# A change to a kernel

A Trainium2 kernel in raw Bass. Each change is traced through the code before it is run; then its result is given, and at the end why.

## The inputs

The reference program's inputs, by name, type and shape:

~~~text
L0_attn_x: float32 [4, 1024, 128]
L0_attn_slope_rate: float32 [8, 1, 1]
L0_attn_qkvu_w: float32 [512, 128]
L0_attn_qkvu_b: float32 [512]
L0_attn_out_w: float32 [128, 128]
L0_attn_out_b: float32 [128]
L0_attn_theta: float32 [8, 1, 16]
L0_ffn_wqkv: float32 [2, 128, 1536]
L0_ffn_q_scale: float32 [2, 64]
L0_ffn_k_scale: float32 [2, 64]
L0_ffn_wo: float32 [2, 512, 128]
L0_ffn_ln_g: float32 [2, 128]
L0_ffn_ln_b: float32 [2, 128]
L0_ffn_w1: float32 [2, 128, 682]
L0_ffn_b1: float32 [2, 682]
L0_ffn_w2: float32 [2, 341, 128]
L0_ffn_b2: float32 [2, 128]
L1_attn_wave_w: float32 [16, 128]
L1_attn_wave_b: float32 [16]
L1_attn_kernel_w: float32 [512, 128]
L1_attn_kernel_b: float32 [512]
L1_attn_out_w: float32 [128, 128]
L1_ffn_gate_w: float32 [128, 8]
L1_ffn_gate_b: float32 [8]
L1_ffn_w1: float32 [8, 128, 128]
L1_ffn_b1: float32 [8, 128]
L1_ffn_w2: float32 [8, 128, 128]
L1_ffn_b2: float32 [8, 128]
L1_ffn_w3: float32 [8, 128, 128]
L1_ffn_b3: float32 [8, 128]
~~~

## The kernel

This version passes the check below. Parts that the changes do not touch are left out, as marked.

~~~python
import math
from contextlib import ExitStack
import concourse.bass as bass
from concourse import mybir
F32 = mybir.dt.float32
BF16 = mybir.dt.bfloat16
I32 = mybir.dt.int32
U32 = mybir.dt.uint32
ALU = mybir.AluOpType
ACT = mybir.ActivationFunctionType
AXX = mybir.AxisListType.X
P = 128
B, N, D = 4, 1024, 128
T = N // P
BLK = 512
J = N // BLK
TB = BLK // P
LN_EPS = 1e-5
H, HD = 8, 16
G = 2
RMS_EPS = 1e-6
TWO_PI_HI, TWO_PI_MID, TWO_PI_LO = 6.28125, 0.0019350051879882812, 3.0199159819e-07
PI_IN = 3.1415925
ROUND = 12582912.0
LAYERS, HB, DH, WIN = 2, 8, 64, 64
INNER = HB * DH
PAIRS = HB // 2
HID = int(D * 4 * 2 / 3)
FB = -(-HID // P)
FW = [min(P, HID - P * i) for i in range(FB)]
HALF = P // 2
MASKED = -1e30
S, KS = 33, 64
CW = 2 * H + H * S
SC = 3
NCH = S // SC
CHUNKS = T * NCH
BCH = TB * NCH
GB = 7
LAG = 2
HALF_TABLE = 2 * NCH - 1
E_ = 8
EARLY = B - 1
def ap3(tensor_ap, dims):
    return bass.AP(tensor=tensor_ap.tensor, offset=tensor_ap.offset, ap=[tensor_ap.ap[0]] + [list(d) for d in dims])
def plan(steps):
    where, nxt, turns = {}, {}, {}
    for part_, b, what, *a in steps:
        for key, pool in KEYS[part_][what](*a):
            i = nxt.get(pool, 0)
            bank = pool[i % len(pool)]
            nxt[pool] = i + 1
            where[(b, *key)] = (bank, turns.get(bank, 0))
            turns[bank] = turns.get(bank, 0) + 1
    return where, turns
PROJ, SCORE, TURN, CB = ("pa", "c1", "pb"), ("sc",), ("ta", "tb"), ("c0", "c1")
FIRST_AT = (0.0, 27.61, 55.22, 82.83)
SECOND_AT = (0.0, 27.61, 55.22, 82.75)
TAIL_AT = 23.47
KIND = (0, 1, 1, 2)
TILE_AT = (
# ... lines 62 to 65 left out
OPENING_AT = (
# ... lines 67 to 70 left out
DENSE_AT = (
# ... lines 72 to 75 left out
HEAD_AT = (
# ... lines 77 to 80 left out
CHUNK = (0, 8, 9, 30, 45, 60, 75, 88)
CHUNK_AT = (
    (19.58, 21.76, 23.03, 28.75, 33.26, 37.55, 41.3, 45.64),
    (19.61, 21.7, 23.03, 28.75, 33.26, 37.54, 41.32, 45.64),
    (19.61, 21.73, 22.85, 28.57, 32.94, 37.47, 41.22, 45.56),
)
X_AHEAD = (0, 4)
FOLD_AT = -1.85
SUM_LAG = 0.43
AT = {
    "pe": {"dense": 0.01, "proj": -2.08, "P": 1.06, "O": 1.24, "turn": -0.54, "v": -0.28, "oT": 1.72, "opening": -0.14, "S": -0.14, "wo": 1.91},
    "act": {"dense": 0.12, "P": 1.12, "rn": -1.72, "X": 0.41, "turn": -0.44, "v": -0.17, "oT": 1.81, "opening": -0.06, "proj": -2.05},
    "dve": {"proj": -1.98, "O": 1.2, "rn": -1.73, "rot": -1.34, "wo": 1.8, "opening": -0.1, "R": 0.75, "S": -0.02, "dense": -0.03},
}
NORMS = (0, 1, 2, 3, 4, 6, 5, 7)
def norm_steps(m):
    return [("mean", m), ("var", m)]
def feed_forward_steps(l, j):
    return norm_steps(2 + 2 * l + j) + [("ff", l, j, f) for f in range(FB)] + [("down", l, j)]
def opening_steps():
    steps = [("zero",), ("xT",)] + [("kq", i) for i in range(2 * J * G)] + [("vu",), ("kt",), ("u",), ("KV",), ("E", 0), ("E", 1), ("heads", 0), ("E", 2), ("heads", 1)]
    steps += [("square", 0), ("E", 3), ("heads", 2), ("rms", 0), ("heads", 3), ("y", 0), ("square", 1), ("ao", 0), ("rms", 1), ("mean", 0), ("y", 1), ("var", 0), ("ao", 1)]
    return steps + [("mean", 1), ("shift", 0, 0), ("var", 1), ("shift", 0, 1)]
def first_times(e, b):
    at = AT[e]
    out = [(time + at["opening"], step) for time, step in zip(OPENING_AT[KIND[b]], opening_steps())]
    if b == 0 and e in ("pe", "dve"):
        out.append((FOLD_AT, ("fold",)))
    for l in range(LAYERS):
        for what, phase in at.items():
            if what not in ("wo", "opening", "dense"):
                out += [(TILE_AT[KIND[b]][T * l + t] + phase, (what, l, t)) for t in range(T)]
        for j in range(J):
            if e != "act":
                out.append((TILE_AT[KIND[b]][T * l + TB * j + TB - 1] + at["wo"], ("wo", l, j)))
            steps = feed_forward_steps(l, j)
            if l == LAYERS - 1:
                steps += norm_steps(6 + j)
            out += [(time + at["dense"], step) for time, step in zip(DENSE_AT[KIND[b]][J * l + j], steps)]
            if l == 0:
                out.append((out[-1][0] + 0.1, ("shift", 1, j)))
    return out
def chunk_time(b, n):
    k = max(i for i in range(len(CHUNK) - 1) if n >= CHUNK[i])
    at = CHUNK_AT[KIND[b]]
    return at[k] + (at[k + 1] - at[k]) * (n - CHUNK[k]) / (CHUNK[k + 1] - CHUNK[k])
def second_times(b):
    lag = {"acc": SUM_LAG, "cT": SUM_LAG + 0.05, "co": SUM_LAG + 0.1}
    out = []
    for j in range(J):
        out += list(zip(HEAD_AT[KIND[b]][j], second_head(j)))
    out.append((HEAD_AT[KIND[b]][0][-1], ("w", 0)))
    for what, *a in second_steps()[HEAD:]:
        if what not in ("x2t", "wk", "pos"):
            out.append((chunk_time(b, when(what, *a)) + lag.get(what, 0), (what, *a)))
    return out
def schedule(e):
    out = []
    for b in range(B):
        out += [(FIRST_AT[b] + time, ("first", b, *step)) for time, step in first_times(e, b)]
        out += [(SECOND_AT[b] + time, ("second", b, *step)) for time, step in second_times(b) if b < B - 1 or time < TAIL_AT]
    return [step for _, step in sorted(out, key=lambda x: x[0])] + tail_steps()
def when(what, *a):
    if what == "w":
        return NCH * (a[0] - 1) + NCH // 2
    return BCH * (a[0] + 1) - 1 if what in ("cT", "co") else a[0]
def second_head(j):
    return [("x2t", j)] + [("wk", t) for t in range(TB * j, TB * (j + 1))] + [("pos", j)]
def second_steps():
    steps = second_head(0) + [("w", 0)]
    for n in range(CHUNKS + LAG):
        if n < CHUNKS:
            steps.append(("g", n))
            if n % NCH == NCH // 2 and n // NCH + 1 < T:
                steps.append(("w", n // NCH + 1))
        if n >= LAG:
            steps.append(("acc", n - LAG))
            if (n - LAG + 1) % BCH == 0:
                j = (n - LAG) // BCH
                steps += [("cT", j), ("co", j)]
        if n == HALF_TABLE - GB:
            steps += second_head(1)
    return steps
HEAD = 2 + TB + 1
OUT_A = (T, T, T, TB)
POS, POS_IDX = 11, 8
CLEAR = 14
GATING_0 = (1, 3, 12)
GATING_AT = (16, 18, 22, 24, 30, 36, 50)
QE = E_ * EARLY * J
QL = QE + E_
QA = QL + E_
def expert_part(q):
    if q < QE:
        m, k = divmod(q, E_ * J)
        return k // J, m, k % J
    return (q - QE) % E_, EARLY, (q - QE) // E_
def gating_steps(m):
    return [("x3T", m, j) for j in range(J)] + [("lg", m, j) for j in range(J)] + [("soft", m), ("rank", m), ("iT", m)]
def moe_steps(q0, q1, stages):
    out = []
    for q in range(q0, q1 + max(stages.values())):
        for what, lag in stages.items():
            if q0 <= q - lag < q1:
                out.append((what, q - lag))
    return out
def merge(main, side):
    out, done = [], 0
    for i, step in enumerate(main):
        out.append(step)
        while done < len(side) and (done + 1) * len(main) <= (i + 1) * len(side):
            out.append(side[done])
            done += 1
    return out + side[done:]
def tail_steps():
    late = second_head(1)
    done = {step for time, step in second_times(B - 1) if time < TAIL_AT}
    second = [("second", B - 1, *x) for x in late + [x for x in second_steps() if x not in late] if x not in done]
    products = {"h1": 0, "h2": 1, "y": 2}
    beside = gating_steps(0)[:4]
    for i, step in enumerate(moe_steps(0, QE, {**products, "vs": 5})):
        beside.append(step)
        m, k = divmod(i, 4 * E_ * J)
        if m == 0 and k in GATING_0:
            beside.append(gating_steps(0)[4 + GATING_0.index(k)])
        if m + 1 < EARLY and k in GATING_AT:
            beside.append(gating_steps(m + 1)[GATING_AT.index(k)])
    beside += [("x3T", EARLY, 0), ("lg", EARLY, 0)] + moe_steps(QE, QL, products)
    last = moe_steps(QL, QA, products)
    behind = [("x3T", EARLY, 1), ("lg", EARLY, 1)] + last[:3] + [("soft", EARLY), ("rank", EARLY)]
    for i, step in enumerate(last[3:]):
        behind.append(step)
        if i % 2 and i < 2 * TB:
            behind.append(("wa", i // 2))
        if step[0] == "y" and step[1] >= QL + 2:
            behind.append(("ws", step[1] - 2))
        if i == 2 * TB:
            behind.append(("iT", EARLY))
    behind += [("ws", QA - 2), ("ws", QA - 1)]
    h = len([x for x in late if x not in done])
    k = len(second) - CLEAR
    return [("moe", B, "load")] + second[:h] + merge(second[h:k], [("moe", B, *x) for x in beside]) + second[k:] + [("moe", B, *x) for x in behind]
FIRST_KEYS = {
    "xT": lambda: [(("xT", j), PROJ) for j in range(J)],
    "kq": lambda i: [(("kq", i), PROJ)],
    "zero": lambda: [], "fold": lambda: [(("fold",), PROJ)],
    "vu": lambda: [(("vu", j), PROJ) for j in range(J)],
    "u": lambda: [(("u", j), PROJ) for j in range(J)],
    "square": lambda j: [],
    "rms": lambda j: [(("rms", j), PROJ)],
    "kt": lambda: [(("kt", p), TURN) for p in range(T // 2)],
    "KV": lambda: [(("KV", j), TURN) for j in range(J)],
    "E": lambda p: [(("E", p, r), (("pa", "pb", "ta", "tb")[r],)) for r in range(4)],
    "heads": lambda p: [(("att",), SCORE)] if p == 0 else [],
    "y": lambda j: [],
    "ao": lambda j: [(("ao", j), PROJ)],
    "mean": lambda m: [(("mean", m), PROJ)],
    "var": lambda m: [(("var", m), PROJ)],
    "shift": lambda l, j: [], "rn": lambda l, t: [], "rot": lambda l, t: [], "X": lambda l, n: [],
    "proj": lambda l, t: [(("qp", l, t), PROJ), (("kp", l, t), PROJ)],
    "v": lambda l, t: [(("vp", l, t), PROJ)],
    "turn": lambda l, t: [(("qT", l, t), TURN), (("kT", l, t), TURN)],
    "S": lambda l, t: [(("S", l, t), SCORE)],
    "P": lambda l, t: [(("PT", l, t, i), TURN) for i in range(2)],
    "R": lambda l, t: [],
# ... lines 246 to 251 left out
SECOND_KEYS = {
# ... lines 253 to 258 left out
MOE_BANKS = ("pa", "pb", "ta", "tb")
FINAL = ("c0", "c1", "pa", "pb", "ta", "tb", "sc", "sc")
MOE_KEYS = {
# ... lines 262 to 267 left out
KEYS = {"first": FIRST_KEYS, "second": SECOND_KEYS, "moe": MOE_KEYS}
def build(nc, A):
    where, turns = plan(schedule("pe"))
    with ExitStack() as ctx:
        def sb(name, shape, dt=F32):
            return ctx.enter_context(nc.sbuf_tensor(name, shape, dt))
        psum = {n: ctx.enter_context(nc.psum_tensor(n, [P, BLK], F32)) for n in ("pa", "pb", "ta", "tb", "c0", "c1")}
        psum["sc"] = ctx.enter_context(nc.psum_tensor("sc", [P, 2, BLK], F32))
# ... lines 276 to 306 left out
        def col(i, rows=P):
            return cols[0:rows, i:i + 1]
# ... lines 309 to 320 left out
        SIZE_A, SIZE_C = 11264, 10144
# ... lines 322 to 324 left out
        def part(which, *shape):
            n = 1
            for s in shape:
                n *= s
            at = used[which]
            used[which] = at + n
            v = (pool_c if which == "c" else pool_a)[:, at:at + n]
            if len(shape) == 1:
                return v
            names = " ".join(f"d{i}" for i in range(len(shape)))
            return v.rearrange(f"p ({names}) -> p {names}", **{f"d{i}": s for i, s in enumerate(shape)})
# ... lines 336 to 342 left out
        KV = part("a", T, D)
# ... lines 344 to 352 left out
        PT = part("b", 2, PAIRS, 2, P)
# ... lines 354 to 382 left out
        prT, wt = (gates[:, k].rearrange("p m (t e) -> p m t e", t=T) for k in (2, 3))
        fin = pool_c[:, 0:B * N].rearrange("p (t d) -> p t d", d=D)
        few = pool_c[:, B * N:B * N + 12 * B * T].rearrange("p (k c) -> p k c", c=B * T)
        fbn = few[:, 0:6, :].rearrange("p k c -> p (k c)").rearrange("p (t c) -> p t c", c=6)
        fmv = few[:, 6:8, :].rearrange("p k c -> p (k c)").rearrange("p (t c) -> p t c", c=2)
        frs, fnb, ftmp = few[:, 8:10, :], few[:, 10, :], few[:, 11, :]
        x3T = pool_a[:, 5 * N:9 * N].rearrange("p (m n) -> p m n", m=B)
        h1s = pool_a[:, 9 * N:10 * N].rearrange("p (a b) -> p a b", a=2)
# ... lines 391 to 396 left out
        def ys(q):
            if QE <= q < QL:
                return ys8[:, q - QE, :]
            return csy[:, (q - QL) % 4, :] if q >= QL + 4 else ys4[:, (q - QL if q >= QL else q) % 4, :]
        def indT(m, at, n):
            return (vm[0:E_] if m == EARLY else wq[0:E_, N * m:N * (m + 1)])[:, at:at + n]
# ... lines 403 to 405 left out
        def lgS(m):
            return (x1, xb)[m % 2][0:E_, 1:1 + N]
# ... lines 408 to 418 left out
        tables = [nc.dram_tensor(f"rows_of_x2_{i}", (N + 1, 2 * D), F32, kind="Internal").ap() for i in range(2)]
        x3_dram = nc.dram_tensor("x3_of_all", (B * N, D), F32, kind="Internal").ap()
        PER = {
# ... lines 422 to 429 left out
        SEM = {n: ctx.enter_context(nc.semaphore(n)) for n in PER}
        MOE = {n: ctx.enter_context(nc.semaphore(f"d_{n}")) for n in ("x3", "max", "exp", "rank", "relu", "experts", "weighted", "sum")}
        filled = {n: ctx.enter_context(nc.semaphore(f"{n}_filled")) for n in psum}
        drained = {n: ctx.enter_context(nc.semaphore(f"{n}_drained")) for n in psum}
        loaded0 = ctx.enter_context(nc.semaphore("first_weights_loaded"))
        loaded1 = ctx.enter_context(nc.semaphore("opening_weights_loaded"))
        loaded = ctx.enter_context(nc.semaphore("weights_loaded"))
        setup = {n: ctx.enter_context(nc.semaphore(f"setup_{n}")) for n in ("dve", "act", "pool", "ready")}
        last = {n: ctx.enter_context(nc.semaphore(f"final_{n}")) for n in ("filled", "vacc", "turned", "v8", "bn", "rstd", "newton", "out_a", "out_v", "stored")}
        def reach(eng, sem, value):
            if not isinstance(value, int) or value > 0:
                eng.wait_ge(sem, value)
                if not isinstance(value, int) and eng in (nc.gpsimd, nc.sync):
                    apart(eng)
        def apart(eng):
            eng.nop(nofuse=True)
        def norm(name, m):
            return ("a_" if m < 2 else "") + "ln_" + name, NORMS.index(m) - (0 if m < 2 else 2)
        def wait_norm(eng, name, m, b):
            sem, n = norm(name, m)
            wait(eng, sem, b, n + 1)
        def wait(eng, name, b, n):
            reach(eng, SEM[name], b * PER[name] + n)
        def wait_filled(eng, key, b):
            if b < 0:
                return
            bank, n = where[(b, *key)]
            reach(eng, filled[bank], n + 1)
            return psum[bank]
        def wait_drained(eng, key, b):
            if b >= 0:
                bank, n = where[(b, *key)]
                reach(eng, drained[bank], n + 1)
        def wait_free(eng, key, b):
            bank, n = where[(b, *key)]
            reach(eng, drained[bank], n)
            return psum[bank]
        def full(key, b):
            return filled[where[(b, *key)][0]]
        def empty(key, b):
            return drained[where[(b, *key)][0]]
        def moe_filled(eng, *key):
            return wait_filled(eng, key, B)
        def moe_drained(eng, *key):
            wait_drained(eng, key, B)
        def moe_free(eng, *key):
            return wait_free(eng, key, B)
        def moe_full(*key):
            return full(key, B)
        def moe_empty(*key):
            return empty(key, B)
        def run(eng, first, second, moe, order="pe"):
            for part_, b, *s in schedule(order):
                if part_ == "first":
                    first(b, *s)
                elif part_ == "second":
                    second(b, *s)
                else:
                    moe(*s)
        def chunk_added(eng, b, n):
            if n % BCH == BCH - 1:
                wait_filled(eng, ("sum", n // BCH), b)
            else:
                wait(eng, "c_acc", b, n + 1 - n // BCH)
        def attention_half(eng, b, j):
            if j:
                return wait_filled(eng, ("att",), b)[:, j, :]
            wait(eng, "a_att", b, 1)
            return psum["sc"][:, 0, :]
        def gel(l, j, f):
            return (lnc, lnq)[f % 2][:, (2 + 2 * l + j) % 2, :]
# ... lines 501 to 504 left out
        def at_start(b):
            return isinstance(b, int) and b == 0
        def final_psum(k):
            return psum["sc"][:, k % J, :] if FINAL[k] == "sc" else psum[FINAL[k]]
        block = ctx.enter_context(nc.Block())
        @block.sync
        def _(sp):
            sp.wait_ge(setup["ready"], 1)
            def first(b, what, *a):
                if what == "v":
                    l, n = a
                    if (l, n) == X_AHEAD and b < B - 1:
                        wait(sp, "a_y", b, 3)
                        sp.dma_start(xtok[:], A["batch"](A["x"], b + 1)).then_inc(SEM["x_loaded"], 16)
                    wait_drained(sp, ("vp", l, n), b)
                    i = T * l + n
                    for rows, at in ((slice(0, HALF), i % 3), (slice(HALF, P), (i + 1) % 3)):
                        sp.dma_start(vmix[rows, at], vring[rows, n % 2]).then_inc(SEM[f"b_mix{n % 2}"], 16)
# ... lines 523 to 541 left out
            def load_x3(m):
                for j in range(J):
                    sp.wait_ge(SEM[f"c_saved{j}"], 16 * (m + 1))
                if m:
                    moe_filled(sp, "x3T", m - 1, J - 1)
                else:
                    wait(sp, "a_y", B - 1, 3)
                sp.dma_start(xtok[:], A["batch"](x3_dram, m)).then_inc(MOE["x3"], 16)
            def moe(what, *a):
                if what == "load":
                    load_x3(0)
                    wait(sp, "b_qk", B - 1, LAYERS * T)
                    for e in range(E_):
                        sp.dma_start(mw[:, e, 0:3, :], A["experts"][e]).then_inc(MOE["experts"], 16)
                        sp.dma_start(mw[:, e, 3, :], A["everywhere"](A["b3"], D * e, D)).then_inc(MOE["experts"], 16)
                elif what == "x3T" and a[1] == J - 1 and a[0] + 1 < EARLY:
                    load_x3(a[0] + 1)
# ... lines 559 to 566 left out
            for i in range(B * J):
                g, j = divmod(i, J)
                sp.wait_ge(last["out_a"], sum(OUT_A[:g]) + (OUT_A[g] if j else TB))
                if j:
                    sp.wait_ge(last["out_v"], T * (g + 1) - sum(OUT_A[:g + 1]))
                sp.dma_start(A["outv"](i), fin[:, TB * i:TB * (i + 1), :]).then_inc(last["stored"], 16)
            for j in range(J):
                sp.wait_ge(SEM[f"c_saved{j}"], 16 * B)
            sp.wait_ge(last["stored"], 16 * B * J)
        @block.gpsimd
        def _(pool):
            pool.sem_inc(setup["ready"], 1)
            nc.gpsimd.memset(x1[:, 0:1], 0.0)
            nc.gpsimd.memset(xb[:, 0:1], 0.0)
            nc.gpsimd.memset(xm[:, 0:1], 0.0)
            nc.gpsimd.memset(keyT[:], 0.0)
            nc.gpsimd.memset(none[:], 0.0)
            nc.gpsimd.memset(vmix[:], 0.0)
            nc.gpsimd.memset(vacc[:], 0.0)
            nc.gpsimd.memset(ones[:], 1.0)
            nc.gpsimd.memset(meanw[:], 1.0 / D).then_inc(setup["pool"], 1)
            pool.wait_ge(setup["pool"], 1)
            def first(b, what, *a):
                pass
            def gather(b, n):
                if n == 0:
                    wait(pool, "c_table0", b, 48)
                if n % BCH == 0:
                    wait(pool, "c_pos", b, POS * (n // BCH) + POS_IDX)
                if n == HALF_TABLE:
                    wait(pool, "c_table1", b, 48)
                if n >= GB:
                    chunk_added(pool, b, n - GB)
                else:
                    chunk_added(pool, b - 1, CHUNKS - 1 - (CHUNKS - 1 - n) % GB)
                t, c = divmod(n, NCH)
                for s in range(SC):
                    pool.indirect_dma_start(
                        gat[:, n % GB, s, :], None, tables[b % 2],
                        bass.IndirectOffsetOnAxis(ap=idx[:, t, SC * c + s:SC * c + s + 1], axis=0),
                    ).then_inc(SEM[f"c_gather{n % GB}"], 16)
            def second(b, what, *a):
                if what == "pos" and a[0] == 0:
                    for n in range(GB - 1):
                        gather(b, n)
                elif what == "g":
                    n = a[0] + GB - 1
                    if n < CHUNKS:
                        gather(b, n)
            def moe(what, *a):
                pass
            run(pool, first, second, moe)
        @block.scalar
        def _(act):
            act.wait_ge(setup["ready"], 1)
            act.wait_ge(loaded0, 16 * n_first)
            def angles():
                act.wait_ge(setup["dve"], 8)
                for g in range(G):
                    nc.scalar.activation(csT[:, g, :], ang[:, g, :], ACT.Sin).then_inc(setup["act"], 1)
            def decays():
                act.wait_ge(loaded1, 16 * n_next)
                for h in range(H):
                    nc.scalar.activation(emask[:, h % 4, h // 4, :], tri, ACT.Exp, scale=slope[:, h:h + 1])
                nc.scalar.activation(es[:], slope_c[:], ACT.Exp).then_inc(setup["act"], 1)
            def log_exp():
                nc.scalar.preload_act_table_set("natural_log_exp_and_others")
            def copy_out(key, dst, b, view=None):
                src = wait_filled(act, key, b)
                nc.scalar.copy(dst, src[:, :] if view is None else view(src)).then_inc(empty(key, b), 1)
            def tiles(n):
                return lambda s: s[:, :].rearrange("p (a b) -> p a b", a=n)
            order = schedule("act")
            silu_follows = {tuple(x[1:]) for x, y in zip(order, order[1:]) if x[0] == y[0] == "second" and x[2] == "pos" and y[2] == "co"}
            def first(b, what, *a):
# ... lines 642 to 646 left out
                elif what == "kq":
# ... lines 648 to 650 left out
                    wait(act, "a_rot", b, i - 3)
                    nc.scalar.activation(silu4[:, i % 4, :], src[:, :], ACT.Silu, bias=kqb[:, i // 4, i % 2:i % 2 + 1]).then_inc(empty(("kq", i), b), 1)
                    if at_start(b) and i == 3:
                        angles()
# ... lines 655 to 661 left out
                elif what == "u":
                    for j in range(J):
                        src = wait_filled(act, ("u", j), b)
                        wait_drained(act, ("xT", J - 1), b)
                        nc.scalar.activation(uT[:, BLK * j:BLK * (j + 1)], src[:, :], ACT.Identity, bias=col(UB)).then_inc(empty(("u", j), b), 1)
                elif what == "square":
                    j, = a
# ... lines 669 to 671 left out
                elif what == "rms":
                    j, = a
                    src = wait_filled(act, ("rms", j), b)
                    nc.scalar.activation(lnq[:, j, :], src[:, :], ACT.Ln, bias=col(REPS)).then_inc(empty(("rms", j), b), 1)
                    wait_drained(act, ("rms", j), b)
                    nc.scalar.activation(lnq[:, j, :], lnq[:, j, :], ACT.Exp, scale=-0.5).then_inc(SEM["a_rstd"], 1)
                elif what == "mean":
                    m, = a
                    wait_drained(act, ("mean", m), b)
                    nc.scalar.activation(lnq[:, m % 2, :], lnc[:, m % 2, :], ACT.Square).then_inc(SEM[norm("square", m)[0]], 1)
                elif what == "var":
                    m, = a
                    src = wait_filled(act, ("var", m), b)
                    nc.scalar.activation(lnq[:, m % 2, :], src[:, :], ACT.Ln, bias=col(EPS)).then_inc(empty(("var", m), b), 1)
                    wait_drained(act, ("var", m), b)
                    nc.scalar.activation(lnq[:, m % 2, :], lnq[:, m % 2, :], ACT.Exp, scale=-0.5).then_inc(SEM[norm("rstd", m)[0]], 1)
                elif what == "proj":
                    l, n = a
# ... lines 690 to 694 left out
                elif what == "rn":
                    l, n = a
                    i = T * l + n
                    wait(act, "b_ss", b, 2 * i + 2)
                    nc.scalar.activation(ssq[:, n % 2, 1, :], ssq[:, n % 2, 0, :], ACT.Ln, scale=65536.0).then_inc(SEM["b_rn"], 1)
                    wait(act, "b_rn", b, 2 * i + 1)
                    nc.scalar.activation(ssq[:, n % 2, 1, :], ssq[:, n % 2, 1, :], ACT.Exp, bias=col(LN256), scale=-0.5).then_inc(SEM["b_rn"], 1)
                elif what == "v":
                    l, n = a
# ... lines 704 to 709 left out
                elif what == "X":
# ... lines 711 to 713 left out
                    for e in range(2):
                        for pr in range(PAIRS):
                            ins = nc.scalar.activation(prob[:, n % 2, pr, e, :], sc[:, e, P * pr:P * (pr + 1)], ACT.Exp,
                                                       bias=nmax[:, n % 2, e, pr:pr + 1], accum_out=rsum[:, n % 2, 2 * pr + e:2 * pr + e + 1])
                    ins.then_inc(empty(("S", l, n), b), 1)
                elif what == "P":
# ... lines 720 to 722 left out
                                 lambda s: s[:, :].rearrange("p (a e c) -> p a e c", a=2, e=2))
                elif what == "oT":
                    l, n = a
                    if n % TB == 0 and l + n:
                        wait_filled(act, ("wo", *divmod((T * l + n) // TB - 1, J)), b)
                    copy_out(("oT", l, n), oT[:, :, P * (n % TB):P * (n % TB + 1)], b, tiles(PAIRS))
                elif what == "ff":
                    l, j, f = a
                    w, key = FW[f], ("gate", l, j, f)
                    src = wait_filled(act, key, b)
                    if f == 2:
                        wait_drained(act, ("up", l, j, 0), b)
                    nc.scalar.activation(gel(l, j, f)[0:w], src[0:w, :], ACT.Gelu, bias=col(BG + FB * l + f, w)).then_inc(empty(key, b), 1)
                    if f == FB - 1:
                        log_exp()
            def second(b, what, *a):
                if what == "x2t":
                    j, = a
                    wait(act, f"c_saved{j}", b, 0)
                    copy_out(("x2t", j), x2tok[:, TB * j:TB * (j + 1), :], b, tiles(TB))
                elif what == "pos":
                    j, = a
                    ts = slice(TB * j, TB * (j + 1))
                    wait_drained(act, ("wk", TB * (j + 1) - 1), b)
                    wait(act, "c_pos", b - 1, POS * (j + 1))
                    nc.scalar.activation(wk[:, ts, 0:2 * H], wk[:, ts, 0:2 * H], ACT.Silu).then_inc(SEM["c_silu"], 1)
                    wait(act, "c_silu", b, 2 * j + 1)
                    nc.scalar.activation(sgt[:, 0, ts], wk[:, ts, 0:H], ACT.Tanh, scale=0.5).then_inc(SEM["c_act"], 1)
                    nc.scalar.activation(sgt[:, 1, ts], wk[:, ts, H:2 * H], ACT.Tanh).then_inc(SEM["c_act"], 1)
                    nc.scalar.activation(wk[:, ts, 2 * H:], wk[:, ts, 2 * H:], ACT.Silu).then_inc(SEM["c_silu"], 1)
                    if (b, "pos", j) not in silu_follows:
                        log_exp()
                elif what == "cT":
                    wait(act, "c_x3", b, TB * a[0])
                    copy_out(("sum", a[0]), cT[:, :], b)
                elif what == "co":
                    j, = a
                    src = wait_filled(act, ("co", j), b)
                    nc.scalar.activation(zc[:], src[:, :].rearrange("p (a b) -> p a b", a=TB), ACT.Silu).then_inc(empty(("co", j), b), 1)
                    log_exp()
                    token_rstd(SEM["c_rstd"], lambda: wait(act, "c_bn", b, T * (j + 1)), lambda: wait(act, "c_rstd", b, 2 * j + 1), TB * j)
            def moe(what, *a):
                if what == "x3T":
                    m, j = a
                    src = moe_filled(act, "x3T", m, j)
                    nc.scalar.copy(x3T[:, m, BLK * j:BLK * (j + 1)], src[:, :]).then_inc(moe_empty("x3T", m, j), 1)
                elif what == "lg":
                    m, j = a
                    src = moe_filled(act, "lg", m, j)
                    if j == 0 and m >= 2:
                        moe_filled(act, "pT", m - 2)
                    nc.scalar.activation(lgS(m)[:, BLK * j:BLK * (j + 1)], src[0:E_, :], ACT.Identity, bias=gb[:]).then_inc(moe_empty("lg", m, j), 1)
                elif what == "soft":
                    m, = a
                    act.wait_ge(MOE["max"], 3 * m + 1)
                    nc.scalar.activation(lgS(m), lgS(m), ACT.Exp, bias=lgs[:, m, 0:1], accum_out=lgs[:, m, 1:2]).then_inc(MOE["exp"], 1)
                elif what == "iT":
                    m, = a
                    for j in range(J):
                        src = moe_filled(act, "iT", m, j)
                        nc.scalar.copy(indT(m, BLK * j, BLK), src[0:E_, :]).then_inc(moe_empty("iT", m, j), 1)
                elif what == "h1":
                    q, = a
                    src = moe_filled(act, "h1", q)
                    nc.scalar.activation(h1s[:, q % 2, :], src[:, :], ACT.Relu, bias=col(C1 + expert_part(q)[0])).then_inc(moe_empty("h1", q), 1)
                elif what == "h2":
                    q, = a
                    src = moe_filled(act, "h2", q)
                    nc.scalar.activation(h2s[:, q % 2, :], src[:, :], ACT.Relu, bias=col(C2 + expert_part(q)[0])).then_inc(moe_empty("h2", q), 1)
                elif what == "y":
                    q, = a
                    moe_drained(act, "y", q)
                    nc.scalar.activation(ys(q), ys(q), ACT.Relu).then_inc(MOE["relu"], 1)
            def token_rstd(sem, stats, logs, at):
                ts = slice(at, at + TB)
                stats()
                nc.scalar.activation(rst[:, 0, ts], mv[:, ts, 1], ACT.Ln, bias=col(EPS)).then_inc(sem, 1)
                logs()
                nc.scalar.activation(rst[:, 1, ts], rst[:, 0, ts], ACT.Exp, scale=-0.5).then_inc(sem, 1)
            run(act, first, second, moe, "act")
            for g in range(B):
                ts = slice(T * g, T * (g + 1))
                act.wait_ge(last["bn"], 2 * T * (g + 1))
                nc.scalar.activation(frs[:, 0, ts], fmv[:, ts, 1], ACT.Ln, bias=col(EPS)).then_inc(last["rstd"], 1)
                act.wait_ge(last["rstd"], 2 * g + 1)
                nc.scalar.activation(frs[:, 1, ts], frs[:, 0, ts], ACT.Exp, scale=-0.5).then_inc(last["rstd"], 1)
                act.wait_ge(last["newton"], 5 * (g + 1))
                for t in range(OUT_A[g]):
                    i = T * g + t
                    nc.scalar.activation(fin[:, i, :], final_psum(i // TB)[:, P * (t % TB):P * (t % TB + 1)], ACT.Identity, bias=fnb[:, i:i + 1],
                                         scale=frs[:, 1, i:i + 1]).then_inc(last["out_a"], 1)
        @block.vector
        def _(dve):
            V = nc.vector
            dve.wait_ge(setup["ready"], 1)
            dve.wait_ge(loaded0, 16 * n_first)
            for g in range(G):
                V.tensor_scalar(ang[:, g, :], posr, col(TH + g), None, ALU.mult)
            V.tensor_copy(identb[:], ident[:]).then_inc(setup["dve"], 1)
            dve.wait_ge(setup["dve"], 1)
            V.tensor_scalar(kk[:, :, :], ang[:, :, :], col(PH), 0.15915494309189535, ALU.add, ALU.mult).then_inc(setup["dve"], 1)
            dve.wait_ge(setup["dve"], 2)
            V.tensor_scalar(kk[:, :, :], kk[:, :, :], ROUND, ROUND, ALU.add, ALU.subtract).then_inc(setup["dve"], 1)
            for i, part_of in enumerate((TWO_PI_HI, TWO_PI_MID, TWO_PI_LO)):
                dve.wait_ge(setup["dve"], 3 + i)
                V.scalar_tensor_tensor(ang[:, :, :], kk[:, :, :], -part_of, ang[:, :, :], ALU.mult, ALU.add).then_inc(setup["dve"], 1)
            dve.wait_ge(setup["dve"], 6)
            V.tensor_scalar(ang[:, :, :], ang[:, :, :], col(PH), PI_IN, ALU.add, ALU.min).then_inc(setup["dve"], 1)
            dve.wait_ge(setup["dve"], 7)
            V.tensor_scalar(ang[:, :, :], ang[:, :, :], -PI_IN, None, ALU.max).then_inc(setup["dve"], 1)
            def shift(dst, src, j, sem):
                V.tensor_copy(dst[0:64], src[0:64, 1 + BLK * j:1 + BLK * (j + 1)]).then_inc(SEM[sem], 1)
                V.tensor_copy(dst[64:P], src[64:P, BLK * j:BLK * (j + 1)]).then_inc(SEM[sem], 1)
            def block_of(x, j):
                return x[:, 1 + BLK * j:1 + BLK * (j + 1)]
            def polish(r, x, t, sem, done):
                V.scalar_tensor_tensor(t, x, -0.5, r, ALU.mult, ALU.mult).then_inc(sem, 1)
                done(1)
                V.tensor_tensor(t, t, r, ALU.mult).then_inc(sem, 1)
                done(2)
                V.scalar_tensor_tensor(r, t, 1.5, r, ALU.add, ALU.mult).then_inc(sem, 1)
                done(3)
            def first(b, what, *a):
                if what == "fold":
                    dve.wait_ge(loaded0, 16 * n_first)
                    src = wait_filled(dve, ("fold",), b)
                    for f, w in enumerate(FW):
                        own = ap3(cols[0:w, BG + f:], [[FB, 2 * LAYERS]])
                        ins = V.tensor_tensor(own, own, ap3(src[0:w, f:], [[FB, 2 * LAYERS]]), ALU.add)
                    ins.then_inc(empty(("fold",), b), 1)
                elif what == "zero":
                    wait_filled(dve, ("O", LAYERS - 1, T - 1), b - 1)
                    V.memset(vp[:], 0.0).then_inc(SEM["a_zero"], 1)
                elif what == "kq":
                    i, = a
                    j, g = i % 4 // 2, i % 2
                    if i == 0:
                        wait_filled(dve, ("vp", LAYERS - 1, T - 1), b - 1)
                    elif i == 4:
                        wait_filled(dve, ("S", LAYERS - 1, T - 1), b - 1)
                    wait_drained(dve, ("kq", i), b)
                    if at_start(b) and i == 0:
                        dve.wait_ge(setup["act"], G)
                    V.tensor_tensor((keyA, qryA)[i // 4][:, g, BLK * j:BLK * (j + 1)], silu4[:, i % 4, :],
                                    csT[:, g, BLK * j:BLK * (j + 1)], ALU.mult).then_inc(SEM["a_rot"], 1)
                elif what == "vu":
                    if at_start(b):
                        dve.wait_ge(loaded1, 16 * n_next)
                    wait(dve, "a_zero", b, 1)
                    for j in range(J):
                        src = wait_filled(dve, ("vu", j), b)
                        for k in range(2):
                            own = ap3(vp[:, TB * j, k, HD * k:], [[H * 2 * HD, TB], [4 * HD, H // 2], [1, HD]])
                            ins = V.tensor_tensor(own, ap3(src[:, HD * k:], [[D, TB], [2 * HD, H // 2], [1, HD]]),
                                                  ap3(vub[:, HD * k:], [[0, TB], [2 * HD, H // 2], [1, HD]]), ALU.add)
                        ins.then_inc(empty(("vu", j), b), 1)
                    if at_start(b):
                        dve.wait_ge(loaded, 16 * n_loads)
                        for l in range(LAYERS):
                            V.tensor_tensor(rot[:, l].rearrange("p t a b c -> p t (a b c)"), rbase,
                                            ap3(qkscale[:, l, :], [[0, T], [1, 256]]), ALU.mult)
                elif what == "KV":
                    wait_filled(dve, ("up", LAYERS - 1, J - 1, FB - 1), b - 1)
                    for j in range(J):
                        src = wait_filled(dve, ("KV", j), b)
                        V.tensor_tensor(KV[:, TB * j:TB * (j + 1), :].rearrange("p t (g c) -> p (t g) c", g=G),
                                        src[:, :].rearrange("p (a b) -> p a b", b=D // G),
                                        ap3(blockd[:], [[0, TB * G], [1, D // G]]), ALU.mult).then_inc(empty(("KV", j), b), 1)
                    wait_drained(dve, ("KV", J - 1), b)
                    V.memset(pre[:, 0, :], 0.0).then_inc(SEM["a_scan"], 1)
                    V.memset(suf[:, T - 1, :], 0.0).then_inc(SEM["a_scan"], 1)
# ... lines 894 to 1018 left out
            def normalize(b, l, t):
                i = T * l + t
                wait(dve, "b_rn", b, 2 * i + 2)
                polish(ssq[:, t % 2, 1, :], ssq[:, t % 2, 0, :], newt[:, 0:16], SEM["b_newton"], lambda k: wait(dve, "b_newton", b, 3 * i + k))
                for w, key in enumerate((("qp", l, t), ("kp", l, t))):
                    src = wait_filled(dve, key, b)
                    V.tensor_tensor(qn[:, t % 2, w, :].rearrange("p (h d) -> p h d", h=HB), src[:, :].rearrange("p (h d) -> p h d", h=HB),
                                    ap3(ssq[:, t % 2, 1, HB * w:HB * (w + 1)], [[1, HB], [0, DH]]), ALU.mult).then_inc(empty(key, b), 1)
            def rotate(b, l, t):
                i = T * l + t
                wait_drained(dve, ("kp", l, t), b)
                if i:
                    wait_filled(dve, ("kT", *divmod(i - 1, T)), b)
                own = qn[:, t % 2]
                V.tensor_tensor(r2.rearrange("p w h (s d) -> p w h s d", s=2), bass.AP(tensor=own.tensor, offset=own.offset + 32, ap=[own.ap[0], [INNER, 2], [DH, HB], [-32, 2], [1, 32]]),
                                ap3(rot[:, l, t, 1, 0, :], [[DH, 2], [0, HB], [32, 2], [1, 32]]), ALU.mult).then_inc(SEM["b_sin"], 1)
                wait(dve, "b_sin", b, i + 1)
                V.tensor_tensor(own.rearrange("p w (h d) -> p w h d", h=HB), own.rearrange("p w (h d) -> p w h d", h=HB),
                                ap3(rot[:, l, t, 0, 0, :], [[DH, 2], [0, HB], [1, DH]]), ALU.mult).then_inc(SEM["b_qk"], 1)
            def token_polish(at, sem, done):
                ts = slice(at, at + TB)
                V.tensor_scalar(rst[:, 0, ts], mv[:, ts, 1], LN_EPS, None, ALU.add).then_inc(sem, 1)
                done(1)
                polish(rst[:, 1, ts], rst[:, 0, ts], newt[:, 0:TB], sem, lambda k: done(1 + k))
# ... lines 1043 to 1103 left out
                        weigh(E_ * i + e, QE + e, i, E_ * (i - 1) + e)
                elif what == "ws":
                    q, = a
                    dve.wait_ge(MOE["relu"], q + 1)
                    for i in range(TB):
                        n = E_ * TB + TB * (q - QL) + i
                        weigh(n, q, i, n - 1 if i else E_ * (TB - 1) + q - QL)
                elif what == "y":
                    q, = a
                    src = moe_filled(dve, "y", q)
                    V.tensor_tensor(ys(q).rearrange("p (t c) -> p t c", t=TB), src[:, :].rearrange("p (t c) -> p t c", t=TB),
                                    ap3(mw[:, expert_part(q)[0], 3, :], [[0, TB], [1, D]]), ALU.add).then_inc(moe_empty("y", q), 1)
            def weigh(n, q, i, last_of):
                e, m, j = expert_part(q)
                y, w = ys(q)[:, P * i:P * (i + 1)], wt[:, m, TB * j + i, e:e + 1]
                if last_of < 0:
                    ins = V.tensor_scalar(wsum[:, e, :], y, w, None, ALU.mult)
                else:
                    dve.wait_ge(MOE["weighted"], last_of + 1)
                    ins = V.scalar_tensor_tensor(wsum[:, e, :], y, w, wsum[:, e, :], ALU.mult, ALU.add)
                ins.then_inc(MOE["weighted"], 1)
            def positions(b, j):
                ts = slice(TB * j, TB * (j + 1))
                p4, l4, f4 = pos[:], lo[:], frac.rearrange("p (t s) c -> p t s c", t=T)[:, ts]
                wait(dve, "c_act", b, 2 * (j + 1))
                wait(dve, "c_w", b - 1, TB * (j + 1))
                def step(i, ins):
                    ins.then_inc(SEM["c_pos"], 1)
                    wait(dve, "c_pos", b, POS * j + i)
                def spread(k):
                    return ap3(fp[:, k, ts], [[1, TB], [0, S]])
                step(1, V.tensor_reduce(fp[:, 0:2, ts], sgt[:, 0:2, ts], AXX, ALU.add))
                step(2, V.tensor_scalar(fp[:, 2, ts], fp[:, 0, ts], 7.5 / H, 8.5, ALU.mult, ALU.add))
                step(3, V.scalar_tensor_tensor(fp[:, 3, ts], fp[:, 1, ts], 16.0 / H, base[:, ts], ALU.mult, ALU.add))
                step(4, V.tensor_tensor(p4, ap3(sidx[:], [[0, TB], [1, S]]), spread(2), ALU.mult))
                step(5, V.tensor_tensor(p4, p4, spread(3), ALU.add))
                step(6, V.tensor_scalar(p4, p4, 0.0, N - 1.0, ALU.max, ALU.min))
                step(7, V.tensor_scalar(l4, p4, 0.5, ROUND, ALU.subtract, ALU.add))
                wait(dve, f"c_gather{(BCH * (j + 1) - 1) % GB}", b - 1, 16 * SC * ((BCH * (j + 1) - 1) // GB + 1))
                step(POS_IDX, V.tensor_scalar(idx[:, ts], l4, ROUND, 1.0, ALU.subtract, ALU.add))
                step(9, V.scalar_tensor_tensor(f4[:, :, :, 1], l4, ROUND, p4, ALU.subtract, ALU.subtract))
                step(10, V.tensor_scalar(f4[:, :, :, 0], f4[:, :, :, 1], 1.0, None, ALU.add))
                V.tensor_scalar(f4[:, :, :, 1], f4[:, :, :, 1], -1.0, None, ALU.mult).then_inc(SEM["c_pos"], 1)
            def ranks(m):
                other = ap3(prT[:, m], [[E_, T], [0, E_], [1, E_]])
                own = ap3(prT[:, m], [[E_, T], [1, E_], [0, E_]])
                moe_drained(dve, "pT", m)
                def step(i, ins):
                    ins.then_inc(MOE["rank"], 1)
                    dve.wait_ge(MOE["rank"], 7 * m + i)
                step(1, V.tensor_tensor(rk1, other, own, ALU.is_gt))
                step(2, V.tensor_tensor(rk2, other, own, ALU.is_equal))
                step(3, V.tensor_tensor(rk2, rk2, ap3(ties[:], [[0, T], [E_, E_], [1, E_]]), ALU.mult))
                step(4, V.tensor_tensor(rk1, rk1, rk2, ALU.add))
                step(5, V.tensor_reduce(cnt[:, m], rk1.rearrange("p t e f -> p (t e) f"), AXX, ALU.add))
                step(6, V.tensor_scalar(ind[:, m], cnt[:, m], 1.5, None, ALU.is_lt))
                V.tensor_tensor(wt[:, m], ind[:, m].rearrange("p (t e) -> p t e", t=T), prT[:, m], ALU.mult).then_inc(MOE["rank"], 1)
            run(dve, first, second, moe, "dve")
            dve.wait_ge(MOE["sum"], 1)
            V.tensor_copy(vacc[:], psum["sc"][:, 0, 0:E_]).then_inc(last["vacc"], 1)
            dve.wait_ge(last["turned"], 1)
            V.tensor_copy(v8[:], psum["sc"][0:E_, 1, 0:D]).then_inc(last["v8"], 1)
            def final_bank(i):
                return final_psum(i // TB)[:, P * (i % TB):P * (i % TB + 1)]
            def final_stats(g):
                dve.wait_ge(last["filled"], g + 1)
                for i in range(T * g, T * (g + 1)):
                    V.bn_stats(fbn[:, i, :], final_bank(i)).then_inc(last["bn"], 1)
                dve.wait_ge(last["bn"], 2 * T * g + T)
                for i in range(T * g, T * (g + 1)):
                    V.bn_aggr(fmv[:, i, :], fbn[:, i, :]).then_inc(last["bn"], 1)
            def final_norm(g):
                ts = slice(T * g, T * (g + 1))
                dve.wait_ge(last["rstd"], 2 * g + 2)
                V.tensor_scalar(frs[:, 0, ts], fmv[:, ts, 1], LN_EPS, None, ALU.add).then_inc(last["newton"], 1)
                dve.wait_ge(last["newton"], 5 * g + 1)
                polish(frs[:, 1, ts], frs[:, 0, ts], ftmp[:, ts], last["newton"], lambda k: dve.wait_ge(last["newton"], 5 * g + 1 + k))
                V.scalar_tensor_tensor(fnb[:, ts], fmv[:, ts, 0], -1.0, frs[:, 1, ts], ALU.mult, ALU.mult).then_inc(last["newton"], 1)
                for i in range(T * g + OUT_A[g], T * (g + 1)):
                    V.tensor_scalar(fin[:, i, :], final_bank(i), fmv[:, i, 0:1], frs[:, 1, i:i + 1], ALU.subtract, ALU.mult).then_inc(last["out_v"], 1)
            for g in range(B):
                final_stats(g)
                if g:
                    final_norm(g - 1)
            final_norm(B - 1)
        @block.tensor
        def _(pe):
            pe.wait_ge(setup["ready"], 1)
            pe.wait_ge(loaded0, 16 * n_first)
            pe.wait_ge(setup["pool"], 1)
            pe.wait_ge(setup["dve"], 1)
            PE = nc.tensor
            mm = PE.matmul
            def turn_tiles(out, src, n=TB):
                for i in range(n):
                    ins = PE.transpose(out[:, P * i:P * (i + 1)], src(i), ident[:])
                return ins
            def first(b, what, *a):
                if what == "xT":
                    wait(pe, "x_loaded", b, 16)
                    for j in range(J):
                        out = wait_free(pe, ("xT", j), b)
                        turn_tiles(out, lambda i: xtok[:, TB * j + i, :]).then_inc(full(("xT", j), b), 1)
                elif what == "kq":
                    i, = a
                    w, j, g = i // 4, i % 4 // 2, i % 2
                    wait_drained(pe, ("xT", j), b)
                    if i < 2:
                        apart(pe)
                    out = wait_free(pe, ("kq", i), b)
                    mm(out[:, :], wkq[:, w, P * g:P * (g + 1)], xin[:, BLK * j:BLK * (j + 1)], start=True, stop=True).then_inc(full(("kq", i), b), 1)
                elif what == "vu":
                    if at_start(b):
                        pe.wait_ge(loaded1, 16 * n_next)
                    for j in range(J):
                        out = wait_free(pe, ("vu", j), b)
                        for i in range(TB):
                            t = TB * j + i
                            ins = mm(out[:, P * i:P * (i + 1)], xin[:, P * t:P * (t + 1)], wvu[:, 0:D], start=True, stop=True)
                        ins.then_inc(full(("vu", j), b), 1)
                elif what == "u":
                    for j in range(J):
                        out = wait_free(pe, ("u", j), b)
                        mm(out[:, :], wvu[:, D:2 * D], xin[:, BLK * j:BLK * (j + 1)], start=True, stop=True).then_inc(full(("u", j), b), 1)
                elif what == "kt":
                    for p in range(T // 2):
                        wait(pe, "a_rot", b, 2 * (p // 2) + 2)
                        out = wait_free(pe, ("kt", p), b)
                        turn_tiles(out, lambda i: keyA[:, i % 2, P * (2 * p + i // 2):P * (2 * p + i // 2 + 1)]).then_inc(full(("kt", p), b), 1)
                elif what == "KV":
                    for j in range(J):
                        wait_drained(pe, ("vu", j), b)
                        wait_drained(pe, ("kt", 2 * j + 1), b)
                        apart(pe)
                        out = wait_free(pe, ("KV", j), b)
                        for t in range(TB * j, TB * (j + 1)):
                            for g in range(G):
                                c = P * (t % TB) + 64 * g
                                v = ap3(vp[:, t, TB * g, 0:], [[4 * HD, 2], [3 * HD, 2], [1, HD]])
                                ins = mm(out[:, c:c + 64], ktok[:, t, P * g:P * (g + 1)], v, start=True, stop=True)
                        ins.then_inc(full(("KV", j), b), 1)
                elif what == "E":
                    p, = a
                    wait(pe, "a_rot", b, 4 + 2 * (p // 2) + 2)
                    outs = [wait_free(pe, ("E", p, r), b) for r in range(4)]
                    for i in range(2):
                        for g in range(G):
                            c, t = 2 * P * i + P * g, 2 * p + i
                            for r in range(4):
                                ins = mm(outs[r][:, c:c + P], keyA[32 * r:32 * r + 32, g, P * t:P * (t + 1)],
                                         qryA[32 * r:32 * r + 32, g, P * t:P * (t + 1)], start=True, stop=True)
                                if i == 1 and g == G - 1:
                                    ins.then_inc(full(("E", p, r), b), 1)
                elif what == "heads":
                    p, = a
                    wait(pe, "a_state", b, G)
                    att = wait_free(pe, ("att",), b)
                    em = em0 if p % 2 else silu4
                    wait_drained(pe, ("E", p, 3), b)
                    j = p // 2
                    if p % 2 == 0:
                        mm(att[:, j, :], identb[:], ap3(none[:], [[0, BLK]]), start=True, stop=False, skip_group_check=True)
                    for i in range(2):
                        t = 2 * p + i
# ... lines 1268 to 1387 left out
            def block_of(x, j):
                return x[:, 1 + BLK * j:1 + BLK * (j + 1)]
# ... lines 1390 to 1499 left out
            def final_tiles(g):
                return [(final_psum(J * g + j)[:, P * i:P * (i + 1)], BLK * j + P * i) for j in range(J) for i in range(TB)]
            def final_rows(g):
                for out, at in final_tiles(g):
                    PE.matmul(out, x3T[:, g, at:at + P], ident[:], start=(at % BLK == 0), stop=False, is_transpose=True, skip_group_check=True)
            def final_sums(g):
                for out, at in final_tiles(g):
                    ins = mm(out, indT(g, at, P), v8[:], start=False, stop=(at % BLK == BLK - P), skip_group_check=True)
                ins.then_inc(last["filled"], 1)
# ... lines 1509 to 1525 left out
def kernel(**inputs):
# ... lines 1527 to 1542 left out
    def pad(a, n, axis):
        width = [(0, 0)] * a.ndim
        width[axis] = (0, n - a.shape[axis])
        return np.pad(a, width)
# ... lines 1547 to 1560 left out
    phase = np.tile(np.repeat(np.array([np.pi / 2, 0.0], np.float32), HD), 4).reshape(P, 1)
# ... lines 1562 to 1600 left out
    for name, a in host.items():
        arrays[f"in_{name}"] = a
        dram[name] = nc.dram_tensor(f"in_{name}", a.shape, mybir.dt.from_np(a.dtype), kind="ExternalInput").ap()
    out = nc.dram_tensor("out", (B, N, D), F32, kind="ExternalOutput").ap()
    def everywhere(row, n):
        return bass.AP(tensor=row.tensor, offset=row.offset, ap=[[0, P], [1, n]])
# ... lines 1607 to 1621 left out
    def batch_of(t, b):
        rows_ = t[b * N:(b + 1) * N] if isinstance(b, int) else t[bass.ds(b * N, N)]
        return rows_.rearrange("(t p) d -> p t d", p=P)
    A = {"x": dram["x"].rearrange("b n d -> (b n) d"), "loads": loads, "batch": batch_of, "flat": lambda t: t,
# ... lines 1626 to 1632 left out
~~~

## The check

Each version is built for the chip and then run in the instruction-level simulator with its race detector on. The run must end, and the outputs must be finite and agree with the reference within bounds. A version can fail by a data race, a semaphore race, a deadlock, NaN or inf, wrong values, a read of memory that it has not written, or a refusal by the build. The simulator fills memory that was never written with NaN and refuses most reads of bytes that still belong to an earlier tile. The race detector takes semaphore waits and drains, with what follows from them, as order. Queue order serves between TensorE's matmuls and transposes, except in the row-tile case below; on another engine it does not order a compute instruction's write after an earlier compute instruction's read, whatever the distance. It also counts as data races, when nothing orders them, two engines on one PSUM bank and 32-partition quadrant, reads included; two matmuls from different row tiles of one tiling mode into one bank and quadrant; and two Pool instructions in which different Q7 cores both read or both write the same 16 partitions, the cores being counted from each operand's start partition. A wait on an engine's compute instruction covers its earlier compute instructions. Most reads of SBUF or PSUM bytes last written under another tensor's name are refused, padding included.

## Change 1, to the kernel above

~~~diff
--- before.py
+++ after.py
@@ -162,7 +162,7 @@
             steps += second_head(1)
     return steps
 HEAD = 2 + TB + 1
-OUT_A = (T, T, T, TB)
+OUT_A = (T, TB + 1, TB + 1, TB)
 POS, POS_IDX = 11, 8
 CLEAR = 14
 GATING_0 = (1, 3, 12)
@@ -800,17 +800,21 @@
                 logs()
                 nc.scalar.activation(rst[:, 1, ts], rst[:, 0, ts], ACT.Exp, scale=-0.5).then_inc(sem, 1)
             run(act, first, second, moe, "act")
+            def final_out(g):
+                act.wait_ge(last["newton"], 5 * (g + 1))
+                for t in range(OUT_A[g]):
+                    i = T * g + t
+                    nc.scalar.activation(fin[:, i, :], final_psum(i // TB)[:, P * (t % TB):P * (t % TB + 1)], ACT.Identity, bias=fnb[:, i:i + 1],
+                                         scale=frs[:, 1, i:i + 1]).then_inc(last["out_a"], 1)
             for g in range(B):
                 ts = slice(T * g, T * (g + 1))
                 act.wait_ge(last["bn"], 2 * T * (g + 1))
                 nc.scalar.activation(frs[:, 0, ts], fmv[:, ts, 1], ACT.Ln, bias=col(EPS)).then_inc(last["rstd"], 1)
                 act.wait_ge(last["rstd"], 2 * g + 1)
                 nc.scalar.activation(frs[:, 1, ts], frs[:, 0, ts], ACT.Exp, scale=-0.5).then_inc(last["rstd"], 1)
-                act.wait_ge(last["newton"], 5 * (g + 1))
-                for t in range(OUT_A[g]):
-                    i = T * g + t
-                    nc.scalar.activation(fin[:, i, :], final_psum(i // TB)[:, P * (t % TB):P * (t % TB + 1)], ACT.Identity, bias=fnb[:, i:i + 1],
-                                         scale=frs[:, 1, i:i + 1]).then_inc(last["out_a"], 1)
+                if g:
+                    final_out(g - 1)
+            final_out(B - 1)
         @block.vector
         def _(dve):
             V = nc.vector
@@ -1181,10 +1185,12 @@
                 V.scalar_tensor_tensor(fnb[:, ts], fmv[:, ts, 0], -1.0, frs[:, 1, ts], ALU.mult, ALU.mult).then_inc(last["newton"], 1)
                 for i in range(T * g + OUT_A[g], T * (g + 1)):
                     V.tensor_scalar(fin[:, i, :], final_bank(i), fmv[:, i, 0:1], frs[:, 1, i:i + 1], ALU.subtract, ALU.mult).then_inc(last["out_v"], 1)
-            for g in range(B):
+            final_stats(0)
+            for g in range(1, B - 1):
                 final_stats(g)
-                if g:
-                    final_norm(g - 1)
+                final_norm(g - 1)
+            final_norm(B - 2)
+            final_stats(B - 1)
             final_norm(B - 1)
         @block.tensor
         def _(pe):
~~~

### Trace

1. Hunks in order.
- Hunk 1: `OUT_A` goes from (8, 8, 8, 4) to (8, 5, 5, 4). It sets the split of `fin` tiles between ScalarE and VectorE, and the `out_a` and `out_v` targets on SP.
- Hunk 2: the ScalarE output loop becomes `final_out(g)`, issued after the Ln/Exp of batch g+1. It touches `bn`, `rstd`, `newton`, `out_a`, `frs`, `fnb`, `fin` and `final_psum`.
- Hunk 3: the VectorE order becomes stats0, stats1, norm0, stats2, norm1, norm2, stats3, norm3. Only stats3 and norm2 swap places.

2. Bank map, from `FINAL` with k = i // TB, TB = 4, T = 8. Batch 0 uses c0, c1. Batch 1 uses pa, pb. Batch 2 uses ta, tb. Batch 3 uses `sc[:,0]` and `sc[:,1]`, each 512 fp32 wide, so each is a separate 2 KiB bank. Tiles t = 0..3 of a batch lie in the first bank and t = 4..7 in the second.

3. Old split. Batches 0 to 2 were read wholly by ScalarE in the output stage. Batch 3 gave t = 0..3 to ScalarE (`sc[:,0]`) and t = 4..7 to VectorE (`sc[:,1]`). The cut fell on a bank edge.

4. New split for g = 1. `final_out(1)` runs `range(5)`, so i = 8..12. For i = 12, k = 3 and the bank is pb, columns 0:128, all 128 partitions. `final_norm(1)` runs `range(T * g + OUT_A[g], T * (g + 1))` = 13..15. There `final_bank(13)` is pb columns 128:256, followed by 256:384 and 384:512. Both engines read pb on the same four quadrants. For g = 2, ScalarE reads tb at i = 20 and VectorE reads tb at i = 21..23.

5. Does anything order the ScalarE read at i = 12 against the VectorE reads at 13..15?
- ScalarE waits `act.wait_ge(last["newton"], 5 * (g + 1))` = 10. `newton` gains 5 per batch: one tensor_scalar, three in `polish`, one for `fnb`. The tenth increment is the `fnb` instruction of norm1, issued before the loop over 13..15, so it does not cover those reads.
- ScalarE also waited `bn` ≥ 2·8·3 = 48 for g = 2. That is the end of stats2, which precedes norm1.
- The first ScalarE wait that follows norm1's loop is `newton` ≥ 15 in `final_out(2)`, or `bn` ≥ 64 before it. Both are issued after `final_out(1)`.
- VectorE in norm1 waits only on `rstd` ≥ 4 and on its own `newton`. The value 4 comes from the Exp of g = 1, issued before `final_out(0)`. VectorE never waits on `out_a`.

No wait links the two accesses in either direction. The Trainium skill page "PSUM — Partial Sum Buffer" states that two engines on one bank and quadrant collide even when both only read and the columns are disjoint. The check counts that as a data race.

6. The same test for g = 2. ScalarE issues `final_out(2)` after the Ln of g = 3, which waits `bn` ≥ 64. That value comes from the bn_aggr of stats3, now issued after the loop of norm2. A wait on an engine's compute instruction covers its earlier compute instructions, so tb at i = 20 follows 21..23. This explains the swap in hunk 3, and it closes g = 2 only. For g = 1, stats2 still comes before norm1.

7. Deadlock check.
- ScalarE: rstd0 (bn 16), rstd1 (bn 32), out0 (newton 5), rstd2 (bn 48), out1 (newton 10), rstd3 (bn 64), out2 (15), out3 (20).
- VectorE: norm0 needs rstd 2, norm1 needs rstd 4, norm2 needs rstd 6, which comes after out0 and stats2. Stats3 needs `filled` 4, and norm3 needs rstd 8.

Every target is produced earlier in one of the two streams, so the printed lines hold no cycle. `bn` counts still rise by 16 per batch in g order, and the wait `2*T*g + T` = 56 for g = 3 is met by its own bn_stats. The TensorE lines that issue `final_rows` and `final_sums` are left out.

8. SP targets. `out_a` cumulative is 8, 13, 18, 22. For i = 2 the target is 8+4 = 12, for i = 3 it is 13, for i = 4 it is 17, for i = 5 it is 18, for i = 6 and 7 it is 22. `out_v` for j = 1 is 8−8 = 0, 16−13 = 3, 24−18 = 6, 32−22 = 10. VectorE increments 0, 3, 3, 4, giving 0, 3, 6, 10. Each semaphore has one incrementing engine, so the stores cover their tiles exactly.

9. Same-engine read of `frs[:, 1]` in the VectorE loop. `polish` ends with `done(3)`, a wait on `newton`, which closes that read-after-write. `fmv` is covered through `bn` and then `rstd`. ScalarE's reads of `fnb` and `frs[:, 1]` follow the `newton` wait. `frs` slices are disjoint per batch.

10. Weighing. Counts, coverage and waits hold everywhere except bank pb in batch 1. There ScalarE's read of tile 12 and VectorE's reads of tiles 13 to 15 are unordered on every schedule. The forecast is a data race from the PSUM bank conflict on pb.

Verdict before the run: it fails with a data race (chance of passing: 4 in 100).

### Result

The version failed with a data race.

~~~text
PsumBankConflict: PSUM bank conflict (core 0): Activation READ(pb) and the earlier DVE READ(pb) both use PSUM bank 1, partitions 0-31, and nothing orders them: the earlier instruction is DVE instruction #2134 and engine Activation is only synchronized with DVE instructions through #2131.
Prior Instruction I-11721 : DVE TensorScalarPtr out=[dt.float32@pool_c_set+1920:[[10144, 128], [1, 128]]] in=[dt.float32@pb_set+384:[[512, 128], [1, 128]], dt.float32@pool_c_set+4318:[[10144, 128], [1, 1]], dt.float32@pool_c_set+4399:[[10144, 128], [1, 1]]] op0=AluOpType.subtract reverse0=False op1=AluOpType.mult reverse1=False apply_transpose=False is_tensor_scalar_addr=False is_scalar_tensor_tensor=False is_tensor_tensor_scan=False negate_second_output=False  update:S[final_out_v]++1
Current Instruction I-7143 : ACT Activation out=[dt.float32@pool_c_set+1536:[[10144, 128], [1, 128]]] in=[dt.float32@pb_set:[[512, 128], [1, 128]], dt.float32@pool_c_set+4428:[[10144, 128], [1, 1]], dt.float32@pool_c_set+4396:[[10144, 128], [1, 1]], 0] func=ActivationFunctionType.Identity  update:S[final_out_a]++1
~~~

## Trying a fix

Step 5 found it: ACT I-7143 reads tile 12 at `pb` column 0, and DVE I-11721 (#2134) reads tile 15 at column 384. The tenth `newton` reaches only #2131. ACT needs the batch's `out_v` total before its second bank; this keeps the split.

~~~diff
--- before.py
+++ after.py
@@ -804,4 +804,6 @@
                 act.wait_ge(last["newton"], 5 * (g + 1))
                 for t in range(OUT_A[g]):
+                    if t == TB:
+                        reach(act, last["out_v"], T * (g + 1) - sum(OUT_A[:g + 1]))
                     i = T * g + t
                     nc.scalar.activation(fin[:, i, :], final_psum(i // TB)[:, P * (t % TB):P * (t % TB + 1)], ACT.Identity, bias=fnb[:, i:i + 1],
~~~

ScalarE waits for `out_v` 3 before tile 12 and 6 before tile 20, so the VectorE reads of `pb` and `tb` come first. Batch 0 needs 0, which `reach` skips; batch 3 never reaches `t == TB`. VectorE needs only `rstd` 4 and 6 for those increments, both issued earlier, so no cycle forms. Later increments follow the counted ones on one engine. A small risk remains from left-out users of `pool_c`, where VectorE now writes more of `fin`. Chance of passing: 93 in 100.

The patched version passed the check.

The run confirms that no fault shows with the `out_v` wait in place; the patched version was not run on a chip. It cures the fault and keeps the 5/3 split. What it gives up is any overlap of ScalarE's tile 12 with VectorE's tiles 13 to 15. At `tb` the wait repeats an order that `bn` ≥ 64 already gives. "VectorE needs only `rstd` 4 and 6" is false: its stream also waits on `filled` and on its own `newton`.

## Why change 1 failed

The rule, stated in the Trainium skill page "PSUM — Partial Sum Buffer": two engines on one bank and quadrant need an order, even as readers of disjoint columns. Before the change, `OUT_A` values of 8 or 4 cut each batch on a bank edge, so the two output loops had no bank in common.

On a chip, that page reports a `PSUM_COLLISION` error and wrong read data when such reads overlap; whether these overlap in time was not run.

The trace in hindsight. One clause is too wide: step 7 says that every target is produced in one of the two streams, but `filled` is raised by TensorE in `final_sums`. Steps 4 and 5 decided the case and hold.

Step 6 closes tb correctly through `bn` ≥ 64, but "This explains the swap in hunk 3" is a guess at intent. The failing run stopped at pb, and the patched version puts its own wait before tile 20 too, so no run tested that closure alone. Step 7 could not see the left-out TensorE lines; the patched version keeps the waits of the changed kernel in their order, adds one on `out_v`, and its run ended, which settles that doubt for the simulator.

To carry over. When a change moves the split of PSUM tiles between ScalarE and VectorE, map each tile index to its bank and check whether the cut still falls on a bank edge. Where it does not, and both sides touch the same quadrants, look for a wait, on whichever engine comes second, that covers the other engine's last access to that bank, not an increment issued before that access. The same holds for writes and for any two of TensorE, ScalarE and VectorE.
